# A change to a kernel

A Trainium2 kernel in raw Bass. Each change is traced through the code before it is run; then its result is given, and at the end why.

## The inputs

From the reference program:

~~~python
kernel_name = 'mk_adaln_d1_jaxref_r8_327db2'
_drawn_inputs = setup_inputs
def setup_inputs(seed: int=0):
    np.random.seed(seed)
    _w = jnp.asarray
    def _L0_attn_setup():
        import jax, jax.numpy as jnp
        import numpy as np
        N_HEADS = 16
        PALACE_PERIOD = 8
        def _palace_mask(T, inter_palace_weight):
            idx = jnp.arange(T) % PALACE_PERIOD
            intra = idx[:, None] == idx[None, :]
            w = jax.nn.sigmoid(inter_palace_weight)
            return jnp.where(intra, jnp.float32(1.0), w)
        key = jax.random.key(seed)
        B, T, D = (2, 256, 128)
        x = jax.random.normal(key, (B, T, D), dtype=jnp.float32)
        inter_palace_weight = jnp.array(0.1, dtype=jnp.float32)
        return {'x': x, 'inter_palace_weight': inter_palace_weight}
    _L0_attn_in = _L0_attn_setup()
    def _L0_ffn_setup():
        import jax, jax.numpy as jnp
        import numpy as np
        B, L, D = (2, 256, 128)
        E = 15
        H = D * 1
        K = 3
        T = 1.0
        key = jax.random.key(seed)
        ks = jax.random.split(key, 12)
        s = 0.02
        return {'x': jax.random.normal(ks[0], (B, L, D), dtype=jnp.float32), 'router_W': jax.random.normal(ks[1], (D, E), dtype=jnp.float32) * s, 'router_b': jnp.zeros((E,), dtype=jnp.float32), 'sW1': jax.random.normal(ks[2], (D, H), dtype=jnp.float32) * s, 'sb1': jnp.zeros((H,), dtype=jnp.float32), 'sW2': jax.random.normal(ks[3], (H, D), dtype=jnp.float32) * s, 'sb2': jnp.zeros((D,), dtype=jnp.float32), 'eW1': jax.random.normal(ks[4], (E, D, H), dtype=jnp.float32) * s, 'eb1': jnp.zeros((E, H), dtype=jnp.float32), 'eW2': jax.random.normal(ks[5], (E, H, D), dtype=jnp.float32) * s, 'eb2': jnp.zeros((E, D), dtype=jnp.float32)}
    _L0_ffn_in = _L0_ffn_setup()
    _L0_c = _w((lambda *s: np.random.randn(*s).astype(np.float32) * 0.05)(2, 128))
    _L0_wmod = _w((lambda *s: np.random.randn(*s).astype(np.float32) * 0.05)(128, 6 * 128) * 128 ** (-0.5))
    _d = {'L0_attn_x': _L0_attn_in['x'], 'L0_attn_inter_palace_weight': _L0_attn_in['inter_palace_weight'], 'L0_ffn_router_W': _L0_ffn_in['router_W'], 'L0_ffn_router_b': _L0_ffn_in['router_b'], 'L0_ffn_sW1': _L0_ffn_in['sW1'], 'L0_ffn_sb1': _L0_ffn_in['sb1'], 'L0_ffn_sW2': _L0_ffn_in['sW2'], 'L0_ffn_sb2': _L0_ffn_in['sb2'], 'L0_ffn_eW1': _L0_ffn_in['eW1'], 'L0_ffn_eb1': _L0_ffn_in['eb1'], 'L0_ffn_eW2': _L0_ffn_in['eW2'], 'L0_ffn_eb2': _L0_ffn_in['eb2'], 'L0_c': _L0_c, 'L0_wmod': _L0_wmod}
    _x0 = _d['L0_attn_x']
    _d['L0_attn_x'] = jax.random.normal(jax.random.fold_in(jax.random.key(seed), 1), (2, 1024, 128), dtype=_x0.dtype)
    del _x0
    return _d
def setup_inputs(seed=0):
    import zlib
    import numpy as np
    out = dict(_drawn_inputs(seed))
    spreads = {'L0_ffn_router_b': (0.0, 0.8),
     'L0_ffn_sb1': (0.0, 0.8),
     'L0_ffn_sb2': (0.0, 0.287),
     'L0_ffn_eb1': (0.0, 0.8),
     'L0_ffn_eb2': (0.0, 0.8)}
    factors = {'L0_ffn_router_W': 8.0,
     'L0_ffn_sW1': 7.359,
     'L0_ffn_sW2': 5.814,
     'L0_ffn_eW1': 8.0,
     'L0_ffn_eW2': 8.0}
    for name, (base, spread) in spreads.items():
        noise = np.random.default_rng([zlib.crc32(name.encode()), seed]).standard_normal(out[name].shape)
        drawn = base * np.exp(spread * noise) if base else spread * noise
        out[name] = jnp.asarray(drawn.astype(out[name].dtype))
    for name, factor in factors.items():
        out[name] = (out[name] * factor).astype(out[name].dtype)
    return out
~~~

## The kernel

This version passes the check below. Parts that the changes do not touch are left out, as marked.

~~~python
from contextlib import ExitStack
import concourse.bass as bass
from concourse import mybir
F32 = mybir.dt.float32
BF16 = mybir.dt.bfloat16
I32 = mybir.dt.int32
U32 = mybir.dt.uint32
ALU = mybir.AluOpType
ACT = mybir.ActivationFunctionType
AX = mybir.AxisListType
RMAX = bass.bass_isa.ReduceOp.max
B, T, D = 2, 1024, 128
H, HD = 16, 8
C = 8
M = T // C
E, K = 15, 3
NT = B * T
TILES = B * C
HG = B * H
G = 4
EPS = 1e-5
SCALE = HD ** -0.5
SAFE_EXPONENT = 60.0
ROUNDING = 1.001
# ... lines 25 to 31 stand in the diff
BODY = 2 * SEC
OUT_AT = 6
H2T_AT, LOGIT_AT, CWT_AT = 12, 20, SEC + 18
SLOTS = 3
CH = 512
HALVES = T // CH
FCH = T // CH
# ... lines 39 to 41 left out
def adaln_block(nc, x, ipw, router_w, router_b, sw1, sb1, sw2, sb2, ew1, eb1, ew2, eb2, cvec, wmod, out,
                force_exact=False):
    ctx = ExitStack()
    with ctx:
        def sb(name, shape, dt=F32):
            return ctx.enter_context(nc.sbuf_tensor(name, shape, dt))
        def ps(name, shape):
            return ctx.enter_context(nc.psum_tensor(name, shape, F32))
        def sem(name):
            return ctx.enter_context(nc.semaphore(name))
        x_sb = sb("x_sb", [128, C, B * D])
        h_sb = sb("h_sb", [128, C, B * D])
        attn = sb("attn", [128, C, B * D])
        hT = sb("hT", [128, NT])
        hw = sb("hw", [128, T])
        rem = sb("rem", [128, 2, T])
        part = sb("part", [128, B, PARTS, 2, T], BF16)
        keys = [sb(f"keys{j}", [KROWS, G, T], BF16) for j in range(2)]
        qry = [sb(f"qry{j}", [KROWS, G, 2, T], BF16) for j in range(2)]
        val = [sb(f"val{j}", [128, C, G, 32]) for j in range(2)]
        prob = [sb(f"prob{j}", [128, G, T]) for j in range(2)]
        oT = sb("oT", [128, T])
        rden = sb("rden", [128, C, G])
# ... lines 65 to 67 left out
        cT = sb("cT", [128, B])
        sil = sb("sil", [128, 4, B])
        silb = sb("silb", [128, B, 128])
        wm = sb("wm", [128, 6 * D])
# ... lines 72 to 77 stand in the diff
        rstd = sb("rstd", [128, B, 3, C])
        rint = sb("rint", [128, B, 2, C], I32)
        reach = sb("reach", [128, 8])
        flag = sb("flag", [128, 1], I32)
        shift = sb("shift", [128, HG, C])
        srem = sb("srem", [128, B * 128])
        spart1 = sb("spart1", [128, PARTS], BF16)
        spart = sb("spart", [128, PARTS, B * 128], BF16)
# ... lines 86 to 89 left out
        b2r = sb("b2r", [E, D])
        w1 = [sb(f"w1_{k}", [128, D]) for k in range(3)]
        w2 = [sb(f"w2_{k}", [128, D]) for k in range(3)]
# ... lines 93 to 98 left out
        ws1 = sb("ws1", [128, D])
        ws2 = sb("ws2", [128, D])
        bs1 = sb("bs1", [128, 1])
        free = part[:].rearrange("p b a s t -> p (b a s t)").bitcast(F32)
        cwb = [free[:, k * T:(k + 1) * T] for k in range(3)]
        cwr = [free[0:1, (3 + k) * T:(4 + k) * T] for k in range(3)]
        cwT = rem[0:E]
        hid = prob[0][:].rearrange("p q (a t) -> p (q a) t", t=CH)
        gat = prob[1][:].rearrange("p q (a t) -> p (q a) t", t=CH)
# ... lines 108 to 136 stand in the diff
        opnd = [sem("opnd0"), sem("opnd1")]
        val_ok = [sem("val_ok0"), sem("val_ok1")]
        filled = sem("filled")
# ... lines 140 to 159 left out
        ffn_mm = sem("ffn_mm")
        ffT_ok = sem("ffT_ok")
        y_mm = sem("y_mm")
# ... lines 163 to 169 stand in the diff
            extra = {H2T_AT: "h2T", LOGIT_AT: "logit", CWT_AT: "cwT"} if last else {}
            told = []
            for j in range(2):
                section = [("score", j, u // G, u % G) for u in range(G * C)]
                section.insert(OUT_AT, ("none" if first and j == 0 else "turn", j, 0, 0))
                told += section
            for at in sorted(extra):
                told.insert(at, (extra[at], 0, 0, 0))
            return told
        FIRST, MIDDLE, LAST = uses(first=True), uses(), uses(last=True)
        def fill_count(it, r, body):
            return BODY * it - (0 if body is FIRST else 1) + sum(u[0] != "none" for u in body[:r + 1])
        def exp_count(it, units):
            return G * STEPS * it + units
        def pv_count(it, step, half):
            return HALVES * STEPS * it - HALVES + HALVES * step + half + 1
        def evac_count(it, j, half):
            return 2 * HALVES * it - HALVES + HALVES * j + half + 1
        def norm_count(it, j):
            return 2 * it + j
        def chunk(b, m, q):
            return FALL * b + FCH * m + q
# ... lines 192 to 197 stand in the diff
            if hi - lo > 1:
                with eng.Fori(lo, hi) as i:
                    for k in range(3):
                        work(i, k)
            else:
                for k in range(3):
                    work(lo, k)
# ... lines 205 to 214 stand in the diff
                sp.dma_start(b2c[:, 0:1], sb2.rearrange("(h o) -> h o", o=1)).then_inc(ld_ffn, 16)
                sp.dma_start(b2r[:], eb2).then_inc(ld_ffn, 16)
                sp.dma_start(ws1[:], sw1).then_inc(ld_ffn, 16)
                sp.dma_start(ws2[:], sw2).then_inc(ld_ffn, 16)
                sp.dma_start(bs1[:], sb1.rearrange("(h o) -> h o", o=1)).then_inc(ld_ffn, 16)
# ... lines 220 to 275 stand in the diff
                    load_group(it, j)
            def load_row(b, e, k):
                sp.dma_start(cwr[k], cw_d[b, bass.ds(e, 1), :]).then_inc(row_ld[k], 16)
# ... lines 279 to 282 left out
            for b in range(B):
# ... lines 284 to 294 left out
                with sp.Fori(1, E // 3) as i:
# ... lines 296 to 301 left out
            for b in range(B):
                sp.wait_ge(y_ok, b + 1)
                sp.dma_start(out_v[b], h_sb[:, :, cols(b)]).then_inc(out_wr, 16)
            sp.wait_ge(out_wr, 16 * B)
        @block.gpsimd
        def _(pool):
# ... lines 308 to 318 left out
            for j in range(2):
                last = nc.gpsimd.memset(val[j][:, :, :, HD:HD + 1], 1.0)
            last.then_inc(consts, 1)
            for j in range(2):
                last = nc.gpsimd.memset(keys[j][:], 1.0)
            last.then_inc(consts, 1)
# ... lines 325 to 341 stand in the diff
                    copy_values(it, j)
            def spread(b, i, k):
                pool.wait_ge(row_ld[k], 16 * (E // 3 * b + i + 1))
                pool.wait_ge(pool_seq, 3 + E * b + 3 * i + k)
                nc.gpsimd.tensor_tensor(spare[:], ones[0:1, 0:1], ones[0:1, 0:1], ALU.mult).then_inc(pool_seq, 1)
                nc.gpsimd.partition_broadcast(cwb[k], cwr[k], 128).then_inc(cwb_ok, 1)
# ... lines 348 to 350 left out
            def weight(i, k):
                spread(0, i, k)
                for q in range(FCH):
# ... lines 354 to 357 left out
                    nc.gpsimd.tensor_tensor(gat[:, 2 * k + q], hid[:, 2 * k + q], cwb[k][:, q * CH:(q + 1) * CH],
                                            ALU.mult).then_inc(gat_ok, 1)
            experts(pool, 0, 0, E // 3, weight)
            def spread1(i, k):
                pool.wait_ge(gat_ok, RING + chunk(1, 3 * i + k - 1, 0))
                spread(1, i, k)
# ... lines 364 to 391 stand in the diff
                act.wait_ge(lsub, b + 1)
                nc.scalar.activation(lg[:, b, 1], lg[:, b, 0], ACT.Exp).then_inc(lexp, 1)
            def weights_to_sbuf(b, src):
                nc.scalar.activation(cwT[:, b], src[0:E, :], ACT.Copy).then_inc(cwT_ok, 1)
            def exps(it, body):
                for r, (kind, j, c, q) in enumerate(body):
                    if kind in ("none", "turn", "logit"):
                        continue
                    act.wait_ge(filled, fill_count(it, r, body))
                    if kind == "h2T":
                        h2_to_sbuf(0, slot[r % SLOTS])
                    elif kind == "cwT":
                        weights_to_sbuf(0, slot[r % SLOTS])
                    else:
                        step = C * j + c
                        if q == 0 and not (body is FIRST and step < 2):
                            act.wait_ge(pv_done, pv_count(it, step - 1, HALVES - 1))
                        nc.scalar.activation(prob[c % 2][:, q, :], slot[r % SLOTS][:], ACT.Exp,
                                             scale=SCALE).then_inc(exp_done, 1)
# ... lines 411 to 413 left out
            with act.Fori(1, ITERS - 1) as it:
                exps(it, MIDDLE)
            exps(ITERS - 1, LAST)
            def hidden(b, m, at, bias, after=None):
                for q in range(FCH):
# ... lines 419 to 421 left out
                    nc.scalar.activation(hid[:, at + q], up_bank[(at + q) % UPB], ACT.Relu,
                                         bias=bias).then_inc(hid_ok, 1)
# ... lines 424 to 448 left out
        def _(dve):
            seq = [0]
            v = nc.vector
            def link(ins):
                seq[0] += 1
                ins.then_inc(dve_seq, 1)
                dve.wait_ge(dve_seq, seq[0])
            dve.wait_ge(act_exp, 2)
            link(v.tensor_scalar(sil[:, 1], sil[:, 0], 1.0, None, ALU.add))
            link(v.reciprocal(sil[:, 2], sil[:, 1]))
            link(v.tensor_tensor(sil[:, 3], sil[:, 2], cT[:], ALU.mult))
            dve.wait_ge(consts, 2)
            for b in range(B):
                v.tensor_scalar(silb[:, b], ones[:], sil[:, 3, b:b + 1], None, ALU.mult).then_inc(silu_ok, 1)
            link(v.tensor_scalar(wcol[:, 1:2], wcol[:, 1:2], 1.0, None, ALU.add))
            v.reciprocal(wcol[:, 2:3], wcol[:, 1:2]).then_inc(silu_ok, 1)
            def statistics(src, b):
                for c in range(C):
                    last = v.bn_stats(stats[:, c], src[:, c, cols(b)])
                link(last)
                for c in range(C):
                    last = v.bn_aggr(mv[:, b, c], stats[:, c])
                link(last)
                var, y, t = rstd[:, b, 0], rstd[:, b, 1], rstd[:, b, 2]
                link(v.tensor_scalar(var, mv[:, b, :, 1], EPS, None, ALU.add))
                link(v.tensor_scalar(rint[:, b, 0], var.bitcast(I32), 1, None, ALU.logical_shift_right))
                link(v.tensor_scalar(rint[:, b, 1], rint[:, b, 0], -1.0, float(0x5F3759DF), ALU.mult, ALU.add))
                link(v.tensor_copy(y, rint[:, b, 1].bitcast(F32)))
                for _ in range(3):
# ... lines 478 to 502 stand in the diff
                link(v.tensor_scalar(dst, dst, 0.0, 2.0, ALU.is_ge, ALU.mult))
                link(v.scalar_tensor_tensor(dst, dst, -1.0, tmp, ALU.add, ALU.mult))
            def cut(b):
                for half in range(HALVES):
                    at = slice(half * CH, (half + 1) * CH)
                    src = hT[:, b * T + half * CH:b * T + (half + 1) * CH]
# ... lines 509 to 532 stand in the diff
            limit = 1.0 if force_exact else -SAFE_EXPONENT / SCALE
            v.tensor_scalar(flag[:], reach[:, 4:5], limit, None, ALU.is_lt).then_inc(flag_ok, 1)
# ... lines 535 to 557 stand in the diff
                v.tensor_copy(spart[:, 0], sT).then_inc(ex_seq, 1)
                dve.wait_ge(ex_seq, 1)
                v.tensor_tensor(srem[:], sT, spart[:, 0], ALU.subtract).then_inc(ex_seq, 1)
                dve.wait_ge(ex_seq, 2)
# ... lines 562 to 568 stand in the diff
            link(v.tensor_copy(gbT[:, 2], gbT[:, 0]))
            link(v.tensor_scalar(gbT[:, 3], gbT[:, 0], b2c[:, 0:1], None, ALU.mult))
            def take_sums(it, j):
                for half in range(HALVES):
                    dve.wait_ge(pv_done, pv_count(it, C * j, half))
                    v.tensor_copy(oT[:, half * CH:(half + 1) * CH],
                                  acc[:, half * CH:(half + 1) * CH]).then_inc(evac, 1)
            def divide(it, j, count, src):
                dve.wait_ge(filled, count)
                sums = src[:].rearrange("m (c q k) -> m c q k", c=C, q=G)
                link(v.reciprocal(rden[:], sums[:, :, :, HD]))
                at = G * HD * (2 * it + j - 1)
                v.tensor_tensor(attn[:, :, at:at + G * HD].rearrange("m c (q d) -> m c q d", q=G),
                                sums[:, :, :, 0:HD], rden[:].unsqueeze(3).broadcast_to((128, C, G, HD)),
                                ALU.mult).then_inc(norm_done, 1)
            def residual(b):
                a = attn[:, :, cols(b)]
                link(v.tensor_tensor(a, a, over_classes(mod[:, 2, cols(b)]), ALU.mult))
                link(v.tensor_tensor(a, a, x_sb[:, :, cols(b)], ALU.add))
            def route(b, src):
                def over_tiles(row):
                    return row.unsqueeze(1).broadcast_to((128, C, E))
                def over_experts(col):
                    return col.unsqueeze(2).broadcast_to((128, C, E))
# ... lines 593 to 596 left out
                v.tensor_tensor(l0, l0, over_experts(lred[:, b, 0]), ALU.subtract).then_inc(lsub, 1)
                dve.wait_ge(lexp, b + 1)
                link(v.tensor_reduce(lred[:, b, 1], l1, AX.X, ALU.add))
                link(v.reciprocal(lred[:, b, 2], lred[:, b, 1]))
                link(v.tensor_tensor(l0, l1, over_experts(lred[:, b, 2]), ALU.mult))
                for c in range(C):
                    last = v.max(top[:, b, c], l0[:, c])
                link(last)
                for c in range(C):
                    last = v.max_index(topi[:, b, c], top[:, b, c], l0[:, c])
                link(last)
                link(v.tensor_copy(topf[:, b], topi[:, b]))
                link(v.tensor_tensor(l1, over_tiles(iota[:]), over_experts(topf[:, b, :, 0]), ALU.is_equal))
                for k in range(1, K):
                    link(v.tensor_tensor(l2, over_tiles(iota[:]), over_experts(topf[:, b, :, k]), ALU.is_equal))
                    link(v.tensor_tensor(l1, l1, l2, ALU.add))
                v.tensor_tensor(l3, l0, l1, ALU.mult).then_inc(cw_ok, 1)
            for it in range(ITERS):
                body = FIRST if it == 0 else LAST if it == ITERS - 1 else MIDDLE
                for j in range(2):
# ... lines 617 to 619 left out
                    r = body.index(("turn", j, 0, 0))
                    divide(it, j, fill_count(it, r, body), slot[r % SLOTS])
                    if (it, j) == (ITERS // 2, 0):
# ... lines 623 to 629 stand in the diff
                        route(0, slot[r % SLOTS])
            take_sums(ITERS, 0)
            divide(ITERS, 0, fill_count(ITERS - 1, len(LAST), LAST) + 1, slot[2])
# ... lines 633 to 639 stand in the diff
                dve.wait_ge(hid_ok, UPB + chunk(1, 0, q) + 1)
                dve.wait_ge(l2_done, RING + FALL)
                v.tensor_copy(gat[:, q + 4], hid[:, q + 4]).then_inc(gat_ok, 1)
            def weight(i, k):
                dve.wait_ge(cwb_ok, E + 3 * i + k + 1)
                for q in range(FCH):
# ... lines 646 to 648 left out
                    v.tensor_tensor(gat[:, 2 * k + q], hid[:, 2 * k + q], cwb[k][:, q * CH:(q + 1) * CH],
                                    ALU.mult).then_inc(gat_ok, 1)
            experts(dve, 1, 0, E // 3, weight)
            for b in range(B):
                dve.wait_ge(y_mm, b + 1)
                v.tensor_tensor(h_sb[:, :, cols(b)], attn[:, :, cols(b)],
                                slot[b][:].rearrange("m (c d) -> m c d", c=C), ALU.add).then_inc(y_ok, 1)
        @block.tensor
        def _(pe):
            mm = nc.tensor.matmul
            def turn(dst, src, lo=0, hi=C):
                for c in range(lo, hi):
# ... lines 661 to 672 stand in the diff
                for half in range(HALVES):
                    turn(slot[b], lambda c: h_sb[:, c, cols(b)], half * C // HALVES,
                         (half + 1) * C // HALVES).then_inc(hT_mm, 1)
            def scores(dst, j, q, c, rows):
                k_c = keys[j][0:rows, q, c * M:(c + 1) * M]
                for half in range(HALVES):
                    lo, hi = half * CH, (half + 1) * CH
                    cuts = [(lo, hi, 1)]
                    if lo <= c * M < hi:
                        cuts = [(lo, c * M, 1), (c * M, (c + 1) * M, 0), ((c + 1) * M, hi, 1)]
                    for a, z, s in cuts:
                        if z > a:
                            last = mm(dst[:, a:z], k_c, qry[j][0:rows, q, s, a:z], start=True, stop=True)
# ... lines 686 to 699 stand in the diff
                last.then_inc(shiftT_mm, 1)
                pe.wait_ge(spart_ok, 2)
            def weigh(jv, cp, half):
                for q in range(G):
                    last = mm(acc[32 * q:32 * q + 32, half * CH:(half + 1) * CH], val[jv][:, cp, q, :],
                              prob[cp % 2][:, q, half * CH:(half + 1) * CH], start=cp == 0, stop=cp == C - 1,
                              tile_position=(0, 32 * q))
                last.then_inc(pv_done, 1)
            def logits(b, dst):
                for c in range(C):
                    last = mm(dst[:, 16 * c:16 * c + E], hT[:, b * T + c * M:b * T + (c + 1) * M], rw[:],
                              start=True, stop=True)
                return last
            def turn_weights(b, dst):
                return turn(dst[0:E], lambda c: lg[:, b, 3, c])
            def free_slot(it, r, body):
# ... lines 716 to 722 left out
                kind, j = body[p][0:2]
                if kind == "turn":
# ... lines 725 to 733 left out
            def attend(it, body):
                for r, (kind, j, c, q) in enumerate(body):
                    if kind == "none":
                        continue
                    dst = slot[r % SLOTS]
                    free_slot(it, r, body)
                    if kind == "turn":
                        pe.wait_ge(evac, evac_count(it, j, HALVES - 1))
                        turn(dst, lambda c: oT[:, c * M:(c + 1) * M]).then_inc(filled, 1)
                    elif kind == "h2T":
                        pe.wait_ge(h_ok, 3)
                        turn(dst, lambda c: h_sb[:, c, cols(0)]).then_inc(filled, 1)
                    elif kind == "logit":
                        pe.wait_ge(h2T_ok, 1)
                        pe.wait_ge(ld_ffn, 112)
                        logits(0, dst).then_inc(filled, 1)
                    elif kind == "cwT":
                        pe.wait_ge(cw_ok, 1)
                        turn_weights(0, dst).then_inc(filled, 1)
                    if kind != "score":
                        continue
                    if c == 0 and q == 0:
                        pe.wait_ge(opnd[j], 16 * (KEY_LOADS + QUERY_LOADS + SHIFT_LOADS) * (it + 1))
                    scores(dst, j, q, c, KROWS).then_inc(filled, 1)
                    step = C * j + c
                    if q % 2 == 1 and not (body is FIRST and step == 0):
                        half, cp, jp = q // 2, (c - 1) % C, j if c else 1 - j
                        if half == 0:
                            pe.wait_ge(exp_done, exp_count(it, G * step))
                            if cp == 0:
                                pe.wait_ge(val_ok[jp], it + 1)
# ... lines 765 to 772 stand in the diff
            attend(ITERS - 1, LAST)
            pe.wait_ge(exp_done, exp_count(ITERS, 0))
            for half in range(HALVES):
                weigh(1, C - 1, half)
            def up(b, m, at, w, fresh=False):
                for q in range(FCH):
                    n = chunk(b, m, q)
                    pe.wait_ge(hid_ok, UPB + n - q if fresh else n + 1)
                    mm(up_bank[(at + q) % UPB], w[:], hT[:, b * T + q * CH:b * T + (q + 1) * CH],
                       start=True, stop=True).then_inc(l1_done, 1)
            def down(b, m, at, w, start=False):
                for q in range(FCH):
                    pe.wait_ge(gat_ok, RING + chunk(b, m, q) + 1)
                    mm(acc[:, q * CH:(q + 1) * CH], w[:], gat[:, at + q], start=start, stop=False).then_inc(l2_done, 1)
            def loaded(b, i, k):
                pe.wait_ge(w_ld[k], 48 * (E // 3 * b + i + 1))
            def routed(b, i, k, last=False):
                if not last:
# ... lines 791 to 794 left out
            def close(b):
                for q in range(FCH):
                    last = mm(acc[:, q * CH:(q + 1) * CH], b2r[:], cwT[:, b, q * CH:(q + 1) * CH], start=False, stop=True)
                last.then_inc(ffn_mm, 1)
# ... lines 799 to 801 left out
            pe.wait_ge(evac, evac_count(ITERS, 0, HALVES - 1))
            turn(slot[2], lambda c: oT[:, c * M:(c + 1) * M]).then_inc(filled, 1)
# ... lines 804 to 807 left out
            pe.wait_ge(h_ok, 4)
            turn(slot[2], lambda c: h_sb[:, c, cols(1)]).then_inc(h2T_mm, 1)
            experts(pe, 0, 2, 3, lambda i, k: routed(0, i, k))
            pe.wait_ge(h2T_ok, 2)
            logits(1, slot[2]).then_inc(logit_mm, 1)
            experts(pe, 0, 3, 4, lambda i, k: routed(0, i, k))
            pe.wait_ge(cw_ok, 2)
            turn_weights(1, slot[2]).then_inc(cwT_mm, 1)
# ... lines 816 to 827 left out
            for b in range(B):
                pe.wait_ge(ffT_ok, FCH * (b + 1))
                turn(slot[b], lambda c: hT[:, b * T + c * M:b * T + (c + 1) * M]).then_inc(y_mm, 1)
# ... lines 831 to 849 left out
~~~

## The check

Each version is built for the chip and then run in the instruction-level simulator with its race detector on. The run must end, and the outputs must be finite and agree with the reference within bounds. A version can fail by a data race, a semaphore race, a deadlock, NaN or inf, wrong values, a read of memory that it has not written, or a refusal by the build. The simulator fills memory that was never written with NaN and refuses most reads of bytes that still belong to an earlier tile. The race detector takes semaphore waits and drains, with what follows from them, as order. Queue order serves between TensorE's matmuls and transposes, except in the row-tile case below; on another engine it does not order a compute instruction's write after an earlier compute instruction's read, whatever the distance. It also counts as data races, when nothing orders them, two engines on one PSUM bank and 32-partition quadrant, reads included; two matmuls from different row tiles of one tiling mode into one bank and quadrant; and two Pool instructions in which different Q7 cores both read or both write the same 16 partitions, the cores being counted from each operand's start partition. A wait on an engine's compute instruction covers its earlier compute instructions. Most reads of SBUF or PSUM bytes last written under another tensor's name are refused, padding included.

## Change 1, to the kernel above

~~~diff
--- before.py
+++ after.py
@@ -25,7 +25,8 @@
 PARTS = 3
 ROWS = PARTS * PARTS * HD
 KROWS = ROWS + PARTS
-KEY_LOADS, QUERY_LOADS, SHIFT_LOADS = PARTS * PARTS, PARTS, 2
+NG = HG // G
+KEY_LOADS, QUERY_LOADS, SHIFT_LOADS = PARTS, 1, 2
 STEPS = 2 * C
 ITERS = HG // G // 2
 SEC = G * C + 1
@@ -72,6 +73,9 @@
         mod = sb("mod", [128, 5, B * D])
         modt = sb("modt", [128, B * D])
         gbT = sb("gbT", [128, 4, B])
+        modT = sb("modT", [128, 3, B])
+        aff = sb("aff", [128, 3, B])
+        wmp = sb("wmp", [128, 2 * D])
         wcol = sb("wcol", [128, 3])
         stats = sb("stats", [128, C, 6])
         mv = sb("mv", [128, B, C, 2])
@@ -108,29 +112,37 @@
         slot = [ps(f"slot{k}", [128, T]) for k in range(SLOTS)]
         acc = ps("acc", [128, T])
         up_bank = [slot[0][:, 0:CH], slot[0][:, CH:T], slot[1][:, 0:CH]]
-        part_d = nc.dram_tensor("part_d", (HG, PARTS, HD, 2, T), BF16, kind="Internal").ap()
+        key_d = nc.dram_tensor("key_d", (NG, PARTS, HD, G, T), BF16, kind="Internal").ap()
+        qry_d = nc.dram_tensor("qry_d", (NG, PARTS, HD, G, 2, T), BF16, kind="Internal").ap()
         shift_d = nc.dram_tensor("shift_d", (PARTS, HG, T), BF16, kind="Internal").ap()
         cw_d = nc.dram_tensor("cw_d", (B, E, T), F32, kind="Internal").ap()
-        ld_mod = sem("ld_mod")
+        ld_c = sem("ld_c")
+        ld_wm = sem("ld_wm")
         ld_x = [sem("ld_x0"), sem("ld_x1")]
         ld_ffn = sem("ld_ffn")
         consts = sem("consts")
         act_exp = sem("act_exp")
         silu_ok = sem("silu_ok")
+        wmp_ok = sem("wmp_ok")
         mod_mm = sem("mod_mm")
+        mod_ok = sem("mod_ok")
+        ca1_ok = sem("ca1_ok")
+        aff_ok = sem("aff_ok")
+        reach_ok = sem("reach_ok")
         h_ok = sem("h_ok")
+        hmod_ok = sem("hmod_ok")
         hT_mm = sem("hT_mm")
         hT_ok = sem("hT_ok")
+        hw_ok = sem("hw_ok")
         rem_ok = sem("rem_ok")
         cut_a = sem("cut_a")
         cut_v = sem("cut_v")
-        part_wr = [sem("part_wr0"), sem("part_wr1")]
+        part_wr = [sem(f"part_wr{k}") for k in range(3)]
         flag_ok = sem("flag_ok")
         ex_ld = sem("ex_ld")
         ex_mm = sem("ex_mm")
         ex_max = sem("ex_max")
         ex_seq = sem("ex_seq")
-        mod_used = sem("mod_used")
         shiftT_mm = sem("shiftT_mm")
         spart_ok = sem("spart_ok")
         shift_wr = sem("shift_wr")
@@ -163,7 +175,6 @@
         y_ok = sem("y_ok")
         out_wr = sem("out_wr")
         dve_seq = sem("dve_seq")
-        act_seq = sem("act_seq")
         pool_seq = sem("pool_seq")
         block = ctx.enter_context(nc.Block())
         def uses(last=False, first=False):
@@ -192,6 +203,24 @@
         def exact_wanted(eng):
             eng.wait_ge(flag_ok, 1)
             return eng.value_load(flag[0:1, 0:1], min_val=0, max_val=1)
+        PART_WRITES = [2 * PARTS, 2 * PARTS, 2 * PARTS]
+        def write_part(eng, b, p, lo, hi, signal):
+            if b == 0:
+                eng.wait_ge(cut_v, (5, 6, 8)[p])
+                eng.wait_ge(cut_a, (3, 4, 4)[p])
+            else:
+                eng.wait_ge(cut_v, 8 + (6, 7, 8)[p])
+            src = part[32 * lo:32 * hi, b, p]
+            lo, hi = NG // B * b + lo, NG // B * b + hi
+            eng.dma_start(key_d[lo:hi, p].rearrange("n d q t -> n (d q) t"), src[:, 0]).then_inc(signal, 16)
+            eng.dma_start(qry_d[lo:hi, p].rearrange("n d q s t -> n (d q) (s t)"),
+                          src.rearrange("f s t -> f (s t)")).then_inc(signal, 16)
+        def in_groups(row):
+            return row.rearrange("p (n q d) -> p n d q", q=G, d=HD)
+        def grouped(row):
+            return row.rearrange("p (n d q) -> p n d q", q=G, d=HD)
+        def over_classes(row):
+            return row.unsqueeze(1).broadcast_to((128, C, D))
         def cols(b):
             return slice(b * D, (b + 1) * D)
         def experts(eng, b, lo, hi, work):
@@ -205,10 +234,10 @@
         @block.sync
         def _(sp):
             with nc.allow_non_contiguous_dma(reason="small transposed vectors"):
-                sp.dma_start(cT[:], cvec.rearrange("b d -> d b")).then_inc(ld_mod, 16)
-                sp.dma_start(wcol[:, 0:1], ipw.partition_broadcast(128)).then_inc(ld_mod, 16)
+                sp.dma_start(cT[:], cvec.rearrange("b d -> d b")).then_inc(ld_c, 16)
                 sp.dma_start(x_sb[:, :, cols(0)], x[0].rearrange("(m c) d -> m c d", c=C)).then_inc(ld_x[0], 16)
-                sp.dma_start(wm[:], wmod).then_inc(ld_mod, 16)
+                sp.dma_start(wcol[:, 0:1], ipw.partition_broadcast(128)).then_inc(ld_c, 16)
+                sp.dma_start(wm[:], wmod).then_inc(ld_wm, 16)
                 sp.dma_start(x_sb[:, :, cols(1)], x[1].rearrange("(m c) d -> m c d", c=C)).then_inc(ld_x[1], 16)
                 sp.dma_start(rw[:], router_w).then_inc(ld_ffn, 16)
                 sp.dma_start(rb[:], router_b.partition_broadcast(128)).then_inc(ld_ffn, 16)
@@ -220,56 +249,50 @@
             def write_shift():
                 sp.dma_start(shift_d.rearrange("p (b h) (c m) -> p b (h c) m", b=B, c=C).rearrange("p b q m -> q p b m"),
                              spart[:].rearrange("q p (b m) -> q p b m", b=B)).then_inc(shift_wr, 16)
-            def write_parts(b):
-                for p in range(PARTS):
-                    sp.wait_ge(cut_v, 8 * b + (5, 6, 8)[p])
-                    sp.wait_ge(cut_a, 4 * b + (3, 4, 4)[p])
-                    sp.dma_start(part_d[b * H:(b + 1) * H, p],
-                                 part[:, b, p].rearrange("f s t -> f (s t)")).then_inc(part_wr[b], 16)
-            def load_keys(dst, g, n, signal):
+            def load_keys(dst, n, signal):
                 for a in range(PARTS):
-                    for r in range(PARTS):
-                        at = HD * (PARTS * a + r)
-                        sp.dma_start(dst[at:at + HD, 0:n], part_d[bass.ds(g, n), a, :, 0].rearrange("g d t -> d g t")
-                                     ).then_inc(signal, 16)
-            def load_queries(dst, g, n, signal):
-                src = part_d[bass.ds(g, n)].rearrange("g p d s t -> (p d) g (s t)")
-                for r in range(PARTS):
-                    at = PARTS * HD * r
-                    sp.dma_start(dst[at:at + PARTS * HD, 0:n].rearrange("k g s t -> k g (s t)"), src
-                                 ).then_inc(signal, 16)
+                    at = HD * PARTS * a
+                    src = key_d[bass.ds(n, 1), a].rearrange("n d q t -> n d (q t)")
+                    sp.dma_start(dst[at:at + PARTS * HD].rearrange("k q t -> k (q t)"),
+                                 src.broadcast_to((PARTS, HD, G * T))).then_inc(signal, 16)
+            def load_queries(dst, n, signal):
+                src = qry_d[bass.ds(n, 1)].rearrange("n p d q s t -> n (p d) (q s t)")
+                sp.dma_start(dst[0:ROWS].rearrange("k q s t -> k (q s t)"),
+                             src.broadcast_to((PARTS, PARTS * HD, G * 2 * T))).then_inc(signal, 16)
             def load_group(it, j):
-                g = 2 * G * it + G * j
+                n = 2 * it + j
                 for s in range(2):
-                    sp.dma_start(qry[j][ROWS:KROWS, :, s], shift_d[:, bass.ds(g, G)]).then_inc(opnd[j], 16)
-                load_keys(keys[j], g, G, opnd[j])
-                load_queries(qry[j], g, G, opnd[j])
+                    sp.dma_start(qry[j][ROWS:KROWS, :, s], shift_d[:, bass.ds(G * n, G)]).then_inc(opnd[j], 16)
+                load_keys(keys[j], n, opnd[j])
+                load_queries(qry[j], n, opnd[j])
+            for p in range(PARTS):
+                write_part(sp, 0, p, 0, 1, part_wr[0])
             sp.wait_ge(spart_ok, 1)
             write_shift()
-            write_parts(0)
             exact = exact_wanted(sp)
             with sp.If(exact > 0):
-                sp.wait_ge(part_wr[0], 16 * PARTS)
-                sp.wait_ge(part_wr[1], 16 * PARTS)
-                with sp.Fori(0, HG) as g:
-                    sp.wait_ge(ex_max, C * g + C)
-                    load_keys(keys[0], g, 1, ex_ld)
-                    load_queries(qry[0], g, 1, ex_ld)
+                for wr, n in zip(part_wr, PART_WRITES):
+                    sp.wait_ge(wr, 16 * n)
+                with sp.Fori(0, NG) as n:
+                    sp.wait_ge(ex_max, G * C * n + C)
+                    load_keys(keys[0], n, ex_ld)
+                    load_queries(qry[0], n, ex_ld)
                 sp.wait_ge(ex_max, C * HG + C)
                 sp.wait_ge(shift_wr, 16)
                 sp.wait_ge(spart_ok, 2)
                 write_shift()
                 sp.wait_ge(shift_wr, 32)
             sp.wait_ge(consts, 5)
+            sp.wait_ge(part_wr[0], 16 * PART_WRITES[0])
             sp.wait_ge(shift_wr, 16)
-            sp.wait_ge(part_wr[0], 16 * PARTS)
-            for j in range(2):
-                load_group(0, j)
+            load_group(0, 0)
+            sp.wait_ge(part_wr[1], 16 * PART_WRITES[1])
+            load_group(0, 1)
             for k in range(3):
                 sp.dma_start(w1[k][:], ew1[k]).then_inc(w_ld[k], 16)
                 sp.dma_start(w2[k][:], ew2[k]).then_inc(w_ld[k], 16)
                 sp.dma_start(b1[k][:], eb1[k].rearrange("(h o) -> h o", o=1)).then_inc(w_ld[k], 16)
-            sp.wait_ge(part_wr[1], 16 * PARTS)
+            sp.wait_ge(part_wr[2], 16 * PART_WRITES[2])
             with sp.Fori(1, ITERS) as it:
                 for j in range(2):
                     sp.wait_ge(filled, BODY * it + SEC * (j + 1) - 1 - BODY)
@@ -325,17 +348,29 @@
             def copy_values(it, j):
                 at = 2 * G * HD * it + G * HD * j
                 nc.gpsimd.tensor_copy(val[j][:, :, :, 0:HD],
-                                      h_sb[:, :, bass.ds(at, G * HD)].rearrange("m c (q d) -> m c q d", q=G)
+                                      h_sb[:, :, bass.ds(at, G * HD)].rearrange("m c (d q) -> m c q d", q=G)
                                       ).then_inc(val_ok[j], 1)
-            pool.wait_ge(h_ok, 1)
+            def modulate(b):
+                pool.wait_ge(hT_mm, HALVES * (b + 1))
+                h_b = h_sb[:, :, cols(b)]
+                nc.gpsimd.tensor_tensor(h_b, h_b, over_classes(mod[:, 1, cols(b)]), ALU.mult).then_inc(hmod_ok, 1)
+                pool.wait_ge(hmod_ok, 2 * b + 1)
+                nc.gpsimd.tensor_tensor(h_b, h_b, over_classes(mod[:, 0, cols(b)]), ALU.add).then_inc(hmod_ok, 1)
+            pool.wait_ge(reach_ok, 1)
+            nc.gpsimd.tensor_copy(spart[:], spart1[:].unsqueeze(2).broadcast_to((128, PARTS, B * 128))
+                                  ).then_inc(spart_ok, 1)
+            pool.wait_ge(ca1_ok, 1)
+            modulate(0)
             pool.wait_ge(consts, 5)
+            pool.wait_ge(hmod_ok, 2)
             for j in range(2):
                 copy_values(0, j)
             for p in range(PARTS):
-                pool.wait_ge(cut_v, 8 + (5, 6, 8)[p])
-                pool.wait_ge(cut_a, 4 + (3, 4, 4)[p])
-                pool.dma_start(part_d[H:2 * H, p], part[:, 1, p].rearrange("f s t -> f (s t)")).then_inc(part_wr[1], 16)
-            pool.wait_ge(h_ok, 2)
+                write_part(pool, 0, p, 1, NG // B, part_wr[1])
+            modulate(1)
+            for p in range(PARTS):
+                write_part(pool, 1, p, 0, NG // B, part_wr[2])
+            pool.wait_ge(hmod_ok, 4)
             with pool.Fori(1, ITERS) as it:
                 for j in range(2):
                     pool.wait_ge(pv_done, pv_count(it, -C if j == 0 else 0, HALVES - 1))
@@ -364,28 +399,36 @@
             experts(pool, 1, 0, E // 3, spread1)
         @block.scalar
         def _(act):
-            seq = [0]
-            def link(ins):
-                seq[0] += 1
-                ins.then_inc(act_seq, 1)
-                act.wait_ge(act_seq, seq[0])
             act.sem_inc(hid_ok, UPB)
-            act.wait_ge(ld_mod, 48)
+            act.wait_ge(ld_c, 32)
             nc.scalar.activation(sil[:, 0], cT[:], ACT.Exp, scale=-1.0).then_inc(act_exp, 1)
             nc.scalar.activation(wcol[:, 1:2], wcol[:, 0:1], ACT.Exp, scale=-1.0).then_inc(act_exp, 1)
-            act.wait_ge(silu_ok, 3)
+            act.wait_ge(ld_wm, 16)
+            nc.scalar.activation(grouped(wmp[:]), in_groups(wm[:, 0:2 * D]), ACT.Copy).then_inc(wmp_ok, 1)
+            act.wait_ge(mod_mm, 1)
+            nc.scalar.activation(modT[:].rearrange("p k b -> p (k b)"), slot[2][:, CH:CH + 3 * B],
+                                 ACT.Copy).then_inc(mod_ok, 1)
+            nc.scalar.activation(mod[:, 0:2], acc[:, 0:CH], ACT.Copy).then_inc(mod_ok, 1)
+            act.wait_ge(mod_mm, 2)
+            nc.scalar.activation(mod[:, 2:4], acc[:, CH:T], ACT.Copy).then_inc(mod_ok, 1)
+            nc.scalar.activation(mod[:, 4], slot[2][:, 0:B * D], ACT.Copy).then_inc(mod_ok, 1)
+            act.wait_ge(aff_ok, 1)
             for b in range(B):
                 if b:
-                    act.wait_ge(cut_v, 8 * b)
+                    act.wait_ge(rem_ok, HALVES)
                 for half in range(HALVES):
                     act.wait_ge(hT_mm, HALVES * b + half + 1)
                     at = slice(half * CH, (half + 1) * CH)
                     nc.scalar.activation(hT[:, b * T + half * CH:b * T + (half + 1) * CH], slot[b][:, at],
-                                         ACT.Copy).then_inc(hT_ok, 1)
-                    link(nc.scalar.activation(hw[:, at], slot[b][:, at], ACT.Copy, scale=wcol[:, 2:3]))
-                    nc.scalar.activation(part[:, b, 0, 1, at], hw[:, at], ACT.Copy).then_inc(cut_a, 1)
-                    act.wait_ge(rem_ok, HALVES * b + half + 1)
-                    nc.scalar.activation(part[:, b, 1, 1, at], rem[:, 1, at], ACT.Copy).then_inc(cut_a, 1)
+                                         ACT.Identity, bias=modT[:, 0, b:b + 1], scale=aff[:, 0, b:b + 1]
+                                         ).then_inc(hT_ok, 1)
+                    nc.scalar.activation(hw[:, at], slot[b][:, at], ACT.Identity, bias=aff[:, 2, b:b + 1],
+                                         scale=aff[:, 1, b:b + 1]).then_inc(hw_ok, 1)
+                    if b == 0:
+                        act.wait_ge(hw_ok, half + 1)
+                        nc.scalar.activation(part[:, b, 0, 1, at], hw[:, at], ACT.Copy).then_inc(cut_a, 1)
+                        act.wait_ge(rem_ok, half + 1)
+                        nc.scalar.activation(part[:, b, 1, 1, at], rem[:, 1, at], ACT.Copy).then_inc(cut_a, 1)
             def h2_to_sbuf(b, src):
                 nc.scalar.activation(hT[:, b * T:(b + 1) * T], src[:], ACT.Copy).then_inc(h2T_ok, 1)
             def exp_logits(b):
@@ -478,25 +521,18 @@
                     link(v.tensor_tensor(t, y, y, ALU.mult))
                     link(v.scalar_tensor_tensor(t, t, -0.5, var, ALU.mult, ALU.mult))
                     link(v.scalar_tensor_tensor(y, t, 1.5, y, ALU.add, ALU.mult))
-            def over_classes(row):
-                return row.unsqueeze(1).broadcast_to((128, C, D))
-            def normalised(src, b, add_row, mul_row):
+            def normalised(src, b, reorder=False):
                 for c in range(C):
-                    last = v.tensor_scalar(h_sb[:, c, cols(b)], src[:, c, cols(b)], mv[:, b, c, 0:1],
+                    z_c, x_c = h_sb[:, c, cols(b)], src[:, c, cols(b)]
+                    if reorder:
+                        z_c, x_c = grouped(z_c), in_groups(x_c)
+                    last = v.tensor_scalar(z_c, x_c, mv[:, b, c, 0:1],
                                            rstd[:, b, 1, c:c + 1], ALU.subtract, ALU.mult)
-                link(last)
+                return last
+            def modulated(b, add_row, mul_row):
                 h_b = h_sb[:, :, cols(b)]
                 link(v.tensor_tensor(h_b, h_b, over_classes(mod[:, mul_row, cols(b)]), ALU.mult))
                 return v.tensor_tensor(h_b, h_b, over_classes(mod[:, add_row, cols(b)]), ALU.add)
-            def take_modulation(ks):
-                for b in range(B):
-                    for k in ks:
-                        src = (acc, slot[2])[b][:, k * D:(k + 1) * D]
-                        if k in (1, 4):
-                            last = v.tensor_scalar(mod[:, k, cols(b)], src, 1.0, None, ALU.add)
-                        else:
-                            last = v.tensor_copy(mod[:, k, cols(b)], src)
-                return last
             def gate(dst, tmp):
                 link(v.tensor_scalar(tmp, dst, -1.0, 0.25, ALU.mult, ALU.max))
                 link(v.tensor_tensor(tmp, tmp, dst, ALU.max))
@@ -509,24 +545,37 @@
                     n = HALVES * b + half
                     dve.wait_ge(hT_ok, n + 1)
                     v.tensor_copy(part[:, b, 0, 0, at], src).then_inc(cut_v, 1)
-                    dve.wait_ge(cut_a, 2 * n + 1)
+                    dve.wait_ge(hw_ok, n + 1)
+                    if b:
+                        link(v.tensor_copy(part[:, b, 0, 1, at], hw[:, at]))
+                    else:
+                        dve.wait_ge(cut_a, 2 * n + 1)
                     v.tensor_tensor(rem[:, 1, at], hw[:, at], part[:, b, 0, 1, at], ALU.subtract).then_inc(rem_ok, 1)
                     dve.wait_ge(cut_v, 4 * n + 1)
                     link(v.tensor_tensor(rem[:, 0, at], src, part[:, b, 0, 0, at], ALU.subtract))
                     v.tensor_copy(part[:, b, 1, 0, at], rem[:, 0, at]).then_inc(cut_v, 1)
+                    if b:
+                        dve.wait_ge(rem_ok, n + 1)
+                        link(v.tensor_copy(part[:, b, 1, 1, at], rem[:, 1, at]))
                     dve.wait_ge(cut_v, 4 * n + 2)
                     v.tensor_tensor(part[:, b, 2, 0, at], rem[:, 0, at], part[:, b, 1, 0, at],
                                     ALU.subtract).then_inc(cut_v, 1)
-                    dve.wait_ge(cut_a, 2 * n + 2)
+                    if b == 0:
+                        dve.wait_ge(cut_a, 2 * n + 2)
                     v.tensor_tensor(part[:, b, 2, 1, at], rem[:, 1, at], part[:, b, 1, 1, at],
                                     ALU.subtract).then_inc(cut_v, 1)
             dve.wait_ge(ld_x[0], 16)
             statistics(x_sb, 0)
-            dve.wait_ge(mod_mm, 1)
-            link(take_modulation((0, 1)))
-            normalised(x_sb, 0, 0, 1).then_inc(h_ok, 1)
+            normalised(x_sb, 0, reorder=True).then_inc(h_ok, 1)
+            dve.wait_ge(mod_ok, 1)
+            link(v.tensor_scalar(aff[:, 0], modT[:, 1], 1.0, None, ALU.add))
+            v.tensor_scalar(aff[:, 1], aff[:, 0], wcol[:, 2:3], None, ALU.mult)
+            v.tensor_scalar(aff[:, 2], modT[:, 0], wcol[:, 2:3], None, ALU.mult).then_inc(aff_ok, 1)
+            dve.wait_ge(mod_ok, 2)
+            v.tensor_scalar(mod[:, 1], mod[:, 1], 1.0, None, ALU.add).then_inc(ca1_ok, 1)
+            v.tensor_reduce(reach[:, 1:2], mod[:, 0], AX.X, ALU.max, apply_absolute_value=True)
+            dve.wait_ge(ca1_ok, 1)
             link(v.tensor_reduce(reach[:, 0:1], mod[:, 1], AX.X, ALU.max, apply_absolute_value=True))
-            link(v.tensor_reduce(reach[:, 1:2], mod[:, 0], AX.X, ALU.max, apply_absolute_value=True))
             link(v.tensor_scalar(reach[:, 2:3], reach[:, 1:2], float(HD) ** 0.5, None, ALU.mult))
             link(v.scalar_tensor_tensor(reach[:, 3:4], reach[:, 0:1], float(D) ** 0.5, reach[:, 2:3], ALU.mult, ALU.add))
             link(v.scalar_tensor_tensor(reach[:, 4:5], reach[:, 3:4], -ROUNDING, reach[:, 3:4], ALU.mult, ALU.mult))
@@ -535,23 +584,20 @@
             link(v.tensor_copy(spart1[:, 0:1], reach[:, 4:5]))
             link(v.tensor_tensor(reach[:, 5:6], reach[:, 4:5], spart1[:, 0:1], ALU.subtract))
             link(v.tensor_copy(spart1[:, 1:2], reach[:, 5:6]))
-            link(v.tensor_tensor(spart1[:, 2:3], reach[:, 5:6], spart1[:, 1:2], ALU.subtract))
-            v.tensor_copy(spart[:], spart1[:].unsqueeze(2).broadcast_to((128, PARTS, B * 128))).then_inc(spart_ok, 1)
+            v.tensor_tensor(spart1[:, 2:3], reach[:, 5:6], spart1[:, 1:2], ALU.subtract).then_inc(reach_ok, 1)
+            cut(0)
             dve.wait_ge(ld_x[1], 16)
-            cut(0)
             statistics(x_sb, 1)
-            normalised(x_sb, 1, 0, 1).then_inc(h_ok, 1)
-            link(take_modulation((2, 3, 4)))
-            v.tensor_copy(gbT[:, 0], acc[:, T - B:T]).then_inc(mod_used, 1)
+            normalised(x_sb, 1, reorder=True).then_inc(h_ok, 1)
             cut(1)
             exact = exact_wanted(dve)
             with dve.If(exact > 0):
                 dve.sem_inc(ex_max, C)
-                with dve.Fori(0, HG) as g:
-                    for c in range(C):
-                        dve.wait_ge(ex_mm, C * g + c + 1)
-                        v.reduce_max(shift[:].rearrange("p g c -> p (g c)")[:, bass.ds(C * g + c, 1)],
-                                     slot[c % 2][:], AX.X, negate=True).then_inc(ex_max, 1)
+                with dve.Fori(0, NG) as n:
+                    for u in range(G * C):
+                        dve.wait_ge(ex_mm, G * C * n + u + 1)
+                        v.reduce_max(shift[:].rearrange("p g c -> p (g c)")[:, bass.ds(G * C * n + u, 1)],
+                                     slot[u % 2][:], AX.X, negate=True).then_inc(ex_max, 1)
                 dve.wait_ge(shiftT_mm, 1)
                 dve.wait_ge(shift_wr, 16)
                 sT = acc[:, 0:B * 128]
@@ -562,7 +608,9 @@
                 v.tensor_copy(spart[:, 1], srem[:]).then_inc(ex_seq, 1)
                 dve.wait_ge(ex_seq, 3)
                 v.tensor_tensor(spart[:, 2], srem[:], spart[:, 1], ALU.subtract).then_inc(spart_ok, 1)
-            dve.wait_ge(mod_used, 1)
+            dve.wait_ge(mod_ok, 4)
+            v.tensor_copy(gbT[:, 0], modT[:, 2])
+            link(v.tensor_scalar(mod[:, 4], mod[:, 4], 1.0, None, ALU.add))
             gate(mod[:, 2], modt[:])
             gate(gbT[:, 0], gbT[:, 1])
             dve.wait_ge(ld_ffn, 112)
@@ -623,7 +671,8 @@
                         dve.wait_ge(norm_done, norm_count(it, j))
                         residual(0)
                         statistics(attn, 0)
-                        normalised(attn, 0, 3, 4).then_inc(h_ok, 1)
+                        link(normalised(attn, 0))
+                        modulated(0, 3, 4).then_inc(h_ok, 1)
                     if (it, j) == (ITERS - 1, 0):
                         r = body.index(("logit", 0, 0, 0))
                         dve.wait_ge(filled, fill_count(it, r, body))
@@ -633,7 +682,8 @@
             dve.wait_ge(norm_done, norm_count(ITERS, 0))
             residual(1)
             statistics(attn, 1)
-            normalised(attn, 1, 3, 4).then_inc(h_ok, 1)
+            link(normalised(attn, 1))
+            modulated(1, 3, 4).then_inc(h_ok, 1)
             dve.wait_ge(logit_mm, 1)
             route(1, slot[2])
             for q in range(FCH):
@@ -661,12 +711,18 @@
                     last = nc.tensor.transpose(dst[:, c * M:(c + 1) * M], src(c), ident[:])
                 return last
             pe.sem_inc(l2_done, RING)
-            pe.wait_ge(ld_mod, 48)
+            pe.wait_ge(wmp_ok, 1)
             pe.wait_ge(silu_ok, 2)
-            for b, dst in enumerate((acc, slot[2])):
-                mm(dst[:, 0:CH], silb[:, b], wm[:, 0:CH], start=True, stop=True)
-                mm(dst[:, CH:5 * D], silb[:, b], wm[:, CH:5 * D], start=True, stop=True)
-            mm(acc[:, T - B:T], wm[:, 5 * D:6 * D], sil[:, 3], start=True, stop=True).then_inc(mod_mm, 1)
+            for k, w_k in enumerate((wmp[:, 0:D], wmp[:, D:2 * D], wm[:, 5 * D:6 * D])):
+                mm(slot[2][:, CH + k * B:CH + (k + 1) * B], w_k, sil[:, 3], start=True, stop=True)
+            def spread_modulation(dst, w, n):
+                for b in range(B):
+                    last = mm(dst.rearrange("p (k b d) -> p k b d", k=n, b=B)[:, :, b], silb[:, b], w,
+                              start=True, stop=True)
+                return last
+            spread_modulation(acc[:, 0:CH], wmp[:], 2).then_inc(mod_mm, 1)
+            spread_modulation(acc[:, CH:T], wm[:, 2 * D:4 * D], 2)
+            spread_modulation(slot[2][:, 0:B * D], wm[:, 4 * D:5 * D], 1).then_inc(mod_mm, 1)
             pe.wait_ge(consts, 2)
             for b in range(B):
                 pe.wait_ge(h_ok, b + 1)
@@ -686,14 +742,14 @@
                 return last
             exact = exact_wanted(pe)
             with pe.If(exact > 0):
-                pe.wait_ge(cut_a, 4 * B)
-                with pe.Fori(0, HG) as g:
-                    pe.wait_ge(ex_ld, 16 * (KEY_LOADS + QUERY_LOADS) * (g + 1))
-                    for c in range(C):
-                        pe.wait_ge(ex_max, C * g + c + C - 1)
-                        scores(slot[c % 2], 0, 0, c, ROWS).then_inc(ex_mm, 1)
+                pe.wait_ge(hw_ok, HALVES * B)
+                with pe.Fori(0, NG) as n:
+                    pe.wait_ge(ex_ld, 16 * (KEY_LOADS + QUERY_LOADS) * (n + 1))
+                    for u in range(G * C):
+                        pe.wait_ge(ex_max, G * C * n + u + C - 1)
+                        scores(slot[u % 2], 0, u // C, u % C, ROWS).then_inc(ex_mm, 1)
                 pe.wait_ge(ex_max, C * HG + C)
-                pe.wait_ge(mod_used, 1)
+                pe.wait_ge(mod_ok, 4)
                 for b in range(B):
                     last = nc.tensor.transpose(acc[:, b * 128:(b + 1) * 128],
                                                shift[:, b * H:(b + 1) * H].rearrange("p h c -> p (h c)"), ident[:])
@@ -765,8 +821,8 @@
                         if cp == 0 and not (body is FIRST and j == 0):
                             pe.wait_ge(evac, evac_count(it, j, half))
                         weigh(jp, cp, half)
-            pe.wait_ge(mod_used, 1)
-            pe.wait_ge(cut_a, 4 * B)
+            pe.wait_ge(mod_ok, 4)
+            pe.wait_ge(hw_ok, HALVES * B)
             attend(0, FIRST)
             with pe.Fori(1, ITERS - 1) as it:
                 attend(it, MIDDLE)
~~~

### Trace

1. Hunks in order.
   - Constants: NG=8, KEY_LOADS=3, QUERY_LOADS=1.
   - SBUF: adds modT, aff and wmp.
   - DRAM: part_d becomes key_d and qry_d.
   - Semaphores: ld_c, ld_wm, wmp_ok, mod_ok, ca1_ok, aff_ok, reach_ok, hmod_ok, hw_ok and a third part_wr are added; ld_mod, mod_used and act_seq go.
   - Helpers: write_part, in_groups, grouped, over_classes.
   - Sync: grouped loads and split part writes.
   - Pool: spart copy, modulate(b), copy_values in (d q) order.
   - ACT: permutes wm, evacuates the modulation, applies the affine in the transposed domain.
   - DVE: only normalises before the transpose; cut(1) makes its own s=1 copies.
   - PE: new modulation matmuls; the exact loop goes by group.

2. Modulation matmuls. `slot[2][:, CH + k*B:...]` covers columns 512..517, the second bank of slot2. `acc[:, 0:CH]` and `acc[:, CH:T]` are acc's two banks; `slot[2][:, 0:B*D]` is slot2's first bank. mod_mm=1 releases ACT to read slot2 bank 1 and acc bank 0 while PE writes acc bank 1 and slot2 bank 0. Could these collide? The Trainium skill's PSUM page puts the hazard at bank and quadrant, and the four banks are disjoint. Each start=True clears bits, not data, and nothing accumulates here.

3. Layout. The PSUM view is (k b d), so for n=2, column 256k+128b+d matches mod[:, k, b*D+d]. wmp holds rows 0 and 1 in (n d q) order. Row 4 comes from wm[:, 4D:5D], rows 2 and 3 from 2D:4D, and modT[:, 2] from 5D:6D. The +1 falls on rows 1 and 4 and in aff[:, 0], as before.

4. Operand shapes. `activation(mod[:, 0:2], acc[:, 0:CH])` pairs [128,2,256] with [128,512]; the matmul pairs output [128,2,128] with moving [128,256]. Counts agree at 512 and 256, and each is legal in access-pattern terms. The Trainium skill does not say that a builder demands equal ranks; this stays a small unknown.

5. Inputs. PE waits wmp_ok, and ACT passed ld_wm=16 before that, so wm has landed. silu_ok=2 covers silb, and sil[:,3] was linked earlier. ACT's dropped silu_ok=3 wait served `wcol[:, 2:3]`, which only DVE now reads, after several links.

6. Affine. DVE waits mod_ok=1, links aff[:,0], writes aff[:,1] and aff[:,2], and increments aff_ok on the last. ACT waits aff_ok, which also orders its own modT write before the bias read. hT=z*(1+s)+shift, and hw is that times wcol2. Partitions of z are in (n d q) order, as are modT rows 0 and 1. This matches.

7. hw and rem reuse. For b=0, ACT waits `hw_ok` half+1 (1, 2) before reading its own hw. For b=1 it waits rem_ok=2: DVE's second subtract had passed cut_a=3, so both ACT reads of hw and both DVE reads are done. Is rem[:,1] overwritten under ACT's read? DVE passed cut_a=2 and 4 in cut(0) before reaching cut(1).

8. cut counts. Each n gives four cut_v increments: 8 after b=0, 16 at the end. In b=1, n=3: part00 makes 13, the linked part01 copy precedes 14, the linked part11 copy precedes 15, and part21 makes 16. write_part's 14, 15, 16 therefore fit. For b=0 the thresholds (5,6,8) with cut_a (3,4,4) match n=1. The part11 copy waits rem_ok n+1, incremented by the subtract that wrote rem[:,1].

9. DRAM writes. For lo=0, hi=1, source partitions 0..31 go to group 0; for lo=1, hi=4, partitions 32..127 go to groups 1..3; for b=1 the groups are 4..7. Each call issues two DMAs for three p, hence 6 per semaphore and 96 increments. (0,0) is loaded after part_wr[0], (0,1) after part_wr[1], later groups after part_wr[2]. No read runs ahead of its write.

10. Loads. Rows 24a+8r+d receive key part a through a zero-stride leading dim of 3. Query rows take (p d) three times, so row 24a+8r+d has query part r: all nine products. A repeated source is allowed by the skill's DMA page. opnd gets 2+3+1=6 completions, 96 per pass, equal to PE's `16 * (KEY_LOADS + QUERY_LOADS + SHIFT_LOADS) * (it + 1)`. The last group is n=7, within bounds.

11. Pool. modulate(0) waits hT_mm=2, so PE has finished reading h_sb's first half and DVE's writes are behind that; ca1_ok covers mod rows 0 and 1. The add waits hmod_ok=1, the copies wait 2. modulate(1) waits hT_mm=4, then 3, and the loop waits 4. The value view (d q) follows the new order. At (2,0) DVE overwrites h_sb half 0; norm_done=4 implies group 3 was weighed, hence val_ok, hence the copies of groups 0..3 are done.

12. spart. reach_ok comes on the last spart1 piece, with earlier ones linked. Pool's spart_ok=1 precedes the sync write; DVE's second increment comes after shift_wr, so the wait is unambiguous.

13. Removed mod_used. PE's reuse of acc and slot2 now waits mod_ok=4, the last ACT evacuation. Slots 0 and 1 wait hw_ok=4, after ACT's last reads of both. gbT[:,0] reads modT[:,2] after mod_ok=4; the following link covers its copy before gate.

14. Deadlock? PE's transposes need h_ok 1 and 2; DVE's second follows cut(0), which needs ACT's b=0 pass, which needs hT_mm 1 and 2 only. Pool's part writes need cut_v=8 for b=0 and 16 for b=1, with cut(0) and cut(1) needing of Pool only its first constants, `ones` and `ident`. Sync writes parts before waiting spart_ok, and Pool raises that without sync. No cycle.

15. Exact branch. Modulation is tiny, so reach is about -128, not below -169.7, and the branch is normally skipped. If forced, unit 32n+u maps to head 4n+u//8, class u%8; the reload waits ex_max=32n+8, that is 32n reductions done. The indices hold.

16. Second norm. `link(normalised(attn, 0))` precedes `modulated(0, 3, 4)`; attn, x_sb and mod rows 2..4 stay in plain order. h_ok reaches 3 and 4 as PE expects. Added SBUF is about 1.1 KiB per partition, and the large printed tensors total about 180 KiB against 208. Whether unseen ACT lines call the removed `link` is not shown.

17. Weighing. No fault was met. The riskiest new access is ACT's overwrite of hw for b=1, closed by `act.wait_ge(rem_ok, HALVES)`. The rank mismatch of step 4 is the main residual doubt. The forecast is a pass.

Verdict before the run: it passes the check (chance of passing: 82 in 100).

### Result

The version passed the check.

## Why change 1 passed

A near version failed with a data race:

~~~text
RaceCondition: Single-core race (core 0)
READ(part) without proper synchronization with prior op WRITE(part) which is DVE instruction #117, but this READ is only synchronized with DVE instructions through #116. The current op is SDMA packets on SWDGE queue 0 (qPoolDynamic) engines 6,7,8,9 (#7 on engine 0).
Prior Instruction I-1677 : DVE TensorCopy wait:S[hw_ok]>=4 out=[dt.bfloat16@part_set+7680:[[12288, 128], [1, 512]]] in=[dt.float32@hw_set+512:[[1024, 128], [1, 512]]]  update:S[dve_seq]++1
[cut]
~~~

From that version to this one:

~~~diff
--- before.py
+++ after.py
@@ -206,7 +206,9 @@
         PART_WRITES = [2 * PARTS, 2 * PARTS, 2 * PARTS]
         def write_part(eng, b, p, lo, hi, signal):
-            eng.wait_ge(cut_v, 8 * b + (5, 6, 8)[p])
             if b == 0:
+                eng.wait_ge(cut_v, (5, 6, 8)[p])
                 eng.wait_ge(cut_a, (3, 4, 4)[p])
+            else:
+                eng.wait_ge(cut_v, 8 + (6, 7, 8)[p])
             src = part[32 * lo:32 * hi, b, p]
             lo, hi = NG // B * b + lo, NG // B * b + hi
~~~

The place where the near version broke was the write of part 0 for b=1. In `cut(1)` the s=1 copy moved from ACT to DVE: `link(v.tensor_copy(part[:, b, 0, 1, at], hw[:, at]))`. It signals only `dve_seq`, so `write_part` must infer it from a later `cut_v`.

For n=3 the increments are 13 (part 0, s=0), 14 (part 1, s=0), 15 (part 2, s=0) and 16 (part 2, s=1). The linked part 0 s=1 copy lies between 13 and 14, the linked part 1 s=1 copy between 14 and 15. `eng.wait_ge(cut_v, 8 + (6, 7, 8)[p])` gives 14, 15 and 16, each behind both halves of its part. For b=0, ACT makes the s=1 copies, and `cut_a` thresholds (3, 4, 4) cover them.

The near version waited `8 * b + (5, 6, 8)[p]`, that is 13 for p=0. The message names a DVE TensorCopy at `part_set+7680` (6144+1024+512: b=1, part 0, s=1, second half), updating `dve_seq`, and a reader synchronized only through #116. The reader is a transfer on the Pool queue, which issues the b=1 writes. Its p=1 wait of 14 left the same gap by the code; that pair is not in the message. The rule, from the check and the message, is that a wait on an engine's compute instruction covers it and that engine's earlier compute instructions, never a later one.

On a chip. No chip run of this version is shown, and a pass in the simulator leaves that open.

The trace in hindsight. The forecast was right. Step 8 decided it: it placed the linked part 0 and part 1 s=1 copies before 14 and 15 and matched them to 14, 15 and 16, which is exactly what the near version lacked. Recounted: six transfers per `part_wr` semaphore give 96, six per `opnd` pass give 96, and `limit` is about -169.7.

The result settles the doubt in step 4 about operand ranks, and step 16's doubts on SBUF space and on unseen ACT lines using the removed `link`: the build accepted the kernel. The space total there was an estimate from printed tensors. The exact branch of step 15 was judged unlikely to be entered; its loops when forced are not run here, so the pass does not settle them.

To carry over. When a copy moves to another engine and signals a different semaphore, recheck every consumer of the buffer: where it relies on another counter of the new engine, as `write_part` does here on `cut_v`, its threshold must name an increment from which the moved copy's completion follows, as it does here from a compute increment that follows the copy.
